# Pair loops of the FFN and expert phases written out for all eight pairs, and the tensor engine's first-pair waits on the set-up of the correction rows rearranged

A Trainium2 kernel in raw Bass, reviewed for correctness before it was run.

## The reference

~~~python
import numpy as np
import jax
import jax.numpy as jnp
def _softmax(x, axis=-1):
    return jax.nn.softmax(x, axis=axis)
def _gelu(x):
    return jax.nn.gelu(x, approximate=True)
def _silu(x):
    return jax.nn.silu(x)
def _sigmoid(x):
    return jax.nn.sigmoid(x)
def _layernorm(x, axis=-1, eps=1e-05):
    m = jnp.mean(x, axis=axis, keepdims=True)
    v = jnp.var(x, axis=axis, keepdims=True)
    return (x - m) / jnp.sqrt(v + eps)
def _scatter_add(tgt, idx, src, axis=0):
    return tgt.at[idx].add(src)
def _segment_sum(src, seg, n):
    return jax.ops.segment_sum(src, seg, n)
kernel_name = 'mk_xattn_ffn_d2_seqx_r2_d22390'
def setup_inputs(seed: int=0):
    np.random.seed(seed)
    _w = jnp.asarray
    def _rec_inputs():
        import jax
        import jax.numpy as jnp
        _rk = jax.random.key(seed)
        x = -0.000125 + 0.9999 * jax.random.normal(jax.random.fold_in(_rk, 1), (16, 256, 2048), jnp.float32)
        _lenS = 256 - jax.random.randint(jax.random.fold_in(_rk, 7), (16,), 0, max(1, 256 // 4) + 1, jnp.int32)
        _lenS2 = 256 - jax.random.randint(jax.random.fold_in(_rk, 8), (16,), 0, max(1, 256 // 4) + 1, jnp.int32)
        _ctx_4096P = jax.random.normal(jax.random.fold_in(_rk, 11), (16, 16, 2048), jnp.float32)
        _ctx_4096c = jax.random.dirichlet(jax.random.fold_in(_rk, 511), 0.3 * jnp.ones((16,), jnp.float32), (16, 256))
        _ctx_4096t = jnp.einsum('bsk,bkd->bsd', _ctx_4096c, _ctx_4096P)
        _ctx_4096t = _ctx_4096t * jax.lax.rsqrt(jnp.mean(jnp.square(_ctx_4096t)) + 1e-12) * 0.953939
        ctx_4096 = -1.52775e-05 + 0.999936 * (_ctx_4096t + 0.3 * jax.random.normal(jax.random.fold_in(_rk, 611), (16, 256, 2048), jnp.float32))
        return (x, ctx_4096)
    x, ctx_4096 = _rec_inputs()
    def _L0_xattn_setup():
        import jax, jax.numpy as jnp
        import numpy as np
        H = 8
        C = 2
        def _autocorrelation(Q, K, V):
            B, L, D = Q.shape
            d = D // H
            q = Q.reshape(B, L, H, d).transpose(0, 2, 1, 3)
            k = K.reshape(B, L, H, d).transpose(0, 2, 1, 3)
            v = V.reshape(B, L, H, d).transpose(0, 2, 1, 3)
            qf = jnp.fft.fft(q, axis=2)
            kf = jnp.fft.fft(k, axis=2)
            corr = jnp.fft.ifft(qf * jnp.conj(kf), axis=2).real
            topk = int(C * np.log(L))
            w, idx = jax.lax.top_k(corr.transpose(0, 1, 3, 2), topk)
            w = jax.nn.softmax(w, axis=-1)
            pos = jnp.arange(L)[:, None]
            out = jnp.zeros_like(v)
            for i in range(topk):
                g = jnp.minimum(idx[:, :, None, :, i] + pos, L - 1)
                out = out + w[:, :, None, :, i] * jnp.take_along_axis(v, g, axis=2)
            return out.transpose(0, 2, 1, 3).reshape(B, L, D)
        key = jax.random.key(seed)
        k1, k2, k3 = jax.random.split(key, 3)
        B, L, D = (16, 256, 2048)
        Q = jax.random.normal(k1, (B, L, D), dtype=jnp.float32)
        K = jax.random.normal(k2, (B, L, D), dtype=jnp.float32)
        V = jax.random.normal(k3, (B, L, D), dtype=jnp.float32)
        return {'Q': Q, 'K': K, 'V': V}
    _L0_xattn_all = _L0_xattn_setup()
    _L0_xattn_in = {k: v for k, v in _L0_xattn_all.items() if k in ()}
    del _L0_xattn_all
    def _L0_ffn_setup():
        import jax, jax.numpy as jnp
        import numpy as np
        RANKS = (8, 16, 32, 64)
        TOPK = 1
        SCALING = 1.0 / 4
        key = jax.random.key(seed)
        ks = jax.random.split(key, 7)
        D_IN, D_OUT, MAX_R, N_RANKS = (2048, 2048, 64, len(RANKS))
        B_, S_ = (4, 1024)
        return {'hidden_states': jax.random.normal(ks[0], (B_, S_, D_IN), jnp.float32), 'W': jax.random.normal(ks[1], (D_OUT, D_IN), jnp.float32) * 0.02, 'b': jax.random.normal(ks[2], (D_OUT,), jnp.float32) * 0.02, 'A': jax.random.normal(ks[3], (MAX_R, D_IN), jnp.float32) * 0.02, 'B': jnp.zeros((D_OUT, MAX_R), jnp.float32) + jax.random.normal(ks[4], (D_OUT, MAX_R), jnp.float32) * 0.02, 'gate_w': jax.random.normal(ks[5], (N_RANKS, D_IN), jnp.float32) * 0.02, 'gate_b': jax.random.normal(ks[6], (N_RANKS,), jnp.float32) * 0.02}
    _L0_ffn_all = _L0_ffn_setup()
    _L0_ffn_in = {k: v for k, v in _L0_ffn_all.items() if k in ('W', 'b', 'A', 'B', 'gate_w', 'gate_b')}
    del _L0_ffn_all
    def _L1_xattn_setup():
        import jax, jax.numpy as jnp
        import numpy as np
        import math
        EPS = 1e-05
        LAMBDA = 0.6
        def _crucial_k(C):
            f = math.floor(LAMBDA * C)
            return f + f % 2
        def _conv1d(y, w):
            return jax.lax.conv_general_dilated(y, w, window_strides=(1,), padding=((3, 3),), dimension_numbers=('NCH', 'OIH', 'NCH'))
        def _norm_active(z, gamma, beta):
            mu = jnp.mean(z, axis=(0, 2), keepdims=True)
            var = jnp.mean((z - mu) ** 2, axis=(0, 2), keepdims=True)
            zn = (z - mu) * jax.lax.rsqrt(var + EPS)
            zn = zn * gamma.reshape(1, -1, 1) + beta.reshape(1, -1, 1)
            return jax.nn.sigmoid(jax.nn.relu(zn))
        key = jax.random.key(seed)
        k1, k2, k3 = jax.random.split(key, 3)
        B, C, L = (32, 128, 2048)
        x = jax.random.normal(k1, (B, C, L), dtype=jnp.float32)
        channel_map = jax.random.normal(k2, (B, C, L), dtype=jnp.float32)
        fan_in = 2 * 7
        bound = 1.0 / math.sqrt(fan_in)
        conv_w = jax.random.uniform(k3, (1, 2, 7), jnp.float32, -bound, bound)
        bn_gamma = jnp.ones((1,), jnp.float32)
        bn_beta = jnp.zeros((1,), jnp.float32)
        return {'x': x, 'channel_map': channel_map, 'conv_w': conv_w, 'bn_gamma': bn_gamma, 'bn_beta': bn_beta}
    _L1_xattn_all = _L1_xattn_setup()
    _L1_xattn_in = {k: v for k, v in _L1_xattn_all.items() if k in ('conv_w', 'bn_gamma', 'bn_beta')}
    del _L1_xattn_all
    def _L1_ffn_setup():
        import jax, jax.numpy as jnp
        import numpy as np
        K_TOP = 8
        key = jax.random.key(seed)
        k1, k2, k3 = jax.random.split(key, 3)
        B, S, H, E = (4, 2048, 2048, 64)
        hidden_states = jax.random.normal(k1, (B, S, H), dtype=jnp.float32)
        router_weight = jax.random.normal(k2, (E, H), dtype=jnp.float32)
        router_bias = jnp.zeros((E,), dtype=jnp.float32)
        expert_bias = jax.random.normal(k3, (E, H), dtype=jnp.float32) * 0.1
        return {'hidden_states': hidden_states, 'router_weight': router_weight, 'router_bias': router_bias, 'expert_bias': expert_bias}
    _L1_ffn_all = _L1_ffn_setup()
    _L1_ffn_in = {k: v for k, v in _L1_ffn_all.items() if k in ('router_weight', 'router_bias', 'expert_bias')}
    del _L1_ffn_all
    return {'x': x, 'ctx_4096': ctx_4096, 'L0_ffn_W': _L0_ffn_in['W'], 'L0_ffn_b': _L0_ffn_in['b'], 'L0_ffn_A': _L0_ffn_in['A'], 'L0_ffn_B': _L0_ffn_in['B'], 'L0_ffn_gate_w': _L0_ffn_in['gate_w'], 'L0_ffn_gate_b': _L0_ffn_in['gate_b'], 'L1_xattn_conv_w': _L1_xattn_in['conv_w'], 'L1_xattn_bn_gamma': _L1_xattn_in['bn_gamma'], 'L1_xattn_bn_beta': _L1_xattn_in['bn_beta'], 'L1_ffn_router_weight': _L1_ffn_in['router_weight'], 'L1_ffn_router_bias': _L1_ffn_in['router_bias'], 'L1_ffn_expert_bias': _L1_ffn_in['expert_bias']}
def reference(x, ctx_4096, L0_ffn_W, L0_ffn_b, L0_ffn_A, L0_ffn_B, L0_ffn_gate_w, L0_ffn_gate_b, L1_xattn_conv_w, L1_xattn_bn_gamma, L1_xattn_bn_beta, L1_ffn_router_weight, L1_ffn_router_bias, L1_ffn_expert_bias):
    import jax
    import jax.numpy as jnp
    def _L0_xattn_ref(Q, K, V):
        import jax, jax.numpy as jnp
        import numpy as np
        H = 8
        C = 2
        def _autocorrelation(Q, K, V):
            B, L, D = Q.shape
            d = D // H
            q = Q.reshape(B, L, H, d).transpose(0, 2, 1, 3)
            k = K.reshape(B, L, H, d).transpose(0, 2, 1, 3)
            v = V.reshape(B, L, H, d).transpose(0, 2, 1, 3)
            qf = jnp.fft.fft(q, axis=2)
            kf = jnp.fft.fft(k, axis=2)
            corr = jnp.fft.ifft(qf * jnp.conj(kf), axis=2).real
            topk = int(C * np.log(L))
            w, idx = jax.lax.top_k(corr.transpose(0, 1, 3, 2), topk)
            w = jax.nn.softmax(w, axis=-1)
            pos = jnp.arange(L)[:, None]
            out = jnp.zeros_like(v)
            for i in range(topk):
                g = jnp.minimum(idx[:, :, None, :, i] + pos, L - 1)
                out = out + w[:, :, None, :, i] * jnp.take_along_axis(v, g, axis=2)
            return out.transpose(0, 2, 1, 3).reshape(B, L, D)
        return _autocorrelation(Q, K, V)
    def _L0_ffn_ref(hidden_states, W, b, A, B, gate_w, gate_b):
        import jax, jax.numpy as jnp
        import numpy as np
        RANKS = (8, 16, 32, 64)
        TOPK = 1
        SCALING = 1.0 / 4
        bsz, seq, d_in = hidden_states.shape
        out = jnp.einsum('bsd,od->bso', hidden_states, W) + b
        x = hidden_states.reshape(-1, d_in)
        scores = x @ gate_w.T + gate_b
        probs = jax.nn.softmax(scores, axis=-1)
        routing_weights, selected = jax.lax.top_k(probs, TOPK)
        routing_weights = routing_weights / jnp.sum(routing_weights, axis=-1, keepdims=True)
        lora_outputs = jnp.stack([x @ A[:r, :].T @ B[:, :r].T for r in RANKS], axis=1)
        sel = jnp.take_along_axis(lora_outputs, selected[:, :, None], axis=1)
        final = jnp.sum(sel * routing_weights[:, :, None], axis=1)
        return out + final.reshape(bsz, seq, -1)
    def _L1_xattn_ref(x, channel_map, conv_w, bn_gamma, bn_beta):
        import jax, jax.numpy as jnp
        import numpy as np
        import math
        EPS = 1e-05
        LAMBDA = 0.6
        def _crucial_k(C):
            f = math.floor(LAMBDA * C)
            return f + f % 2
        def _conv1d(y, w):
            return jax.lax.conv_general_dilated(y, w, window_strides=(1,), padding=((3, 3),), dimension_numbers=('NCH', 'OIH', 'NCH'))
        def _norm_active(z, gamma, beta):
            mu = jnp.mean(z, axis=(0, 2), keepdims=True)
            var = jnp.mean((z - mu) ** 2, axis=(0, 2), keepdims=True)
            zn = (z - mu) * jax.lax.rsqrt(var + EPS)
            zn = zn * gamma.reshape(1, -1, 1) + beta.reshape(1, -1, 1)
            return jax.nn.sigmoid(jax.nn.relu(zn))
        B, C, L = x.shape
        k = _crucial_k(C)
        cm = jnp.moveaxis(channel_map, 1, 2)
        _, topk_idx = jax.lax.top_k(cm, k)
        b_idx = jnp.arange(B)[:, None, None]
        l_idx = jnp.arange(L)[None, :, None]
        mask = jnp.zeros((B, L, C), x.dtype).at[b_idx, l_idx, topk_idx].set(1.0)
        crucial_channels = jnp.moveaxis(mask, 2, 1)
        subcrucial_channels = 1.0 - crucial_channels
        crucial_features = crucial_channels * x
        subcrucial_features = subcrucial_channels * x
        c_max = jnp.max(crucial_features, axis=1, keepdims=True)
        c_avg = jnp.mean(crucial_features, axis=1, keepdims=True) * (C / k)
        s_max = jnp.max(subcrucial_features, axis=1, keepdims=True)
        s_avg = jnp.mean(subcrucial_features, axis=1, keepdims=True) * (C / (C - k))
        crucial_x = jnp.concatenate([c_max, c_avg], axis=1)
        subcrucial_x = jnp.concatenate([s_max, s_avg], axis=1)
        A_S1 = _norm_active(_conv1d(crucial_x, conv_w), bn_gamma, bn_beta)
        A_S2 = _norm_active(_conv1d(subcrucial_x, conv_w), bn_gamma, bn_beta)
        return crucial_features * A_S1 + subcrucial_features * A_S2
    def _L1_ffn_ref(hidden_states, router_weight, router_bias, expert_bias):
        import jax, jax.numpy as jnp
        import numpy as np
        K_TOP = 8
        B, S, H = hidden_states.shape
        E = router_weight.shape[0]
        T = B * S
        flat = hidden_states.reshape(T, H)
        logits = jnp.einsum('th,eh->te', flat, router_weight) + router_bias
        scores = jax.nn.softmax(logits, axis=-1)
        topk_w, topk_idx = jax.lax.top_k(scores, K_TOP)
        w_sum = topk_w.sum(axis=-1, keepdims=True)
        w_dense = jnp.zeros((T, E), dtype=scores.dtype).at[jnp.arange(T)[:, None], topk_idx].add(topk_w)
        bias_mix = jnp.einsum('te,eh->th', w_dense, expert_bias)
        out = flat * w_sum + bias_mix
        return out.reshape(B, S, H)
    x = x + _L0_xattn_ref(_layernorm(x, axis=-1), ctx_4096, ctx_4096)
    x = x + _L0_ffn_ref(_layernorm(x, axis=-1), L0_ffn_W, L0_ffn_b, L0_ffn_A, L0_ffn_B, L0_ffn_gate_w, L0_ffn_gate_b)
    x = x + _L1_xattn_ref(_layernorm(x, axis=-1), ctx_4096, L1_xattn_conv_w, L1_xattn_bn_gamma, L1_xattn_bn_beta)
    x = x + _L1_ffn_ref(_layernorm(x, axis=-1), L1_ffn_router_weight, L1_ffn_router_bias, L1_ffn_expert_bias)
    return x
_drawn_inputs = setup_inputs
def setup_inputs(seed=0):
    import zlib
    import numpy as np
    out = dict(_drawn_inputs(seed))
    spreads = {'L1_ffn_router_bias': (0.0, 2.0)}
    factors = {'L0_ffn_b': 4.682, 'L0_ffn_gate_b': 30.389}
    for name, (base, spread) in spreads.items():
        noise = np.random.default_rng([zlib.crc32(name.encode()), seed]).standard_normal(out[name].shape)
        drawn = base * np.exp(spread * noise) if base else spread * noise
        out[name] = jnp.asarray(drawn.astype(out[name].dtype))
    for name, factor in factors.items():
        out[name] = (out[name] * factor).astype(out[name].dtype)
    return out
~~~

## The kernel before

This version passed the check below.

Parts that the change does not touch are left out, as marked.

~~~python
import math
import numpy as np
import concourse.bass as bass
from concourse import mybir
from concourse.alu_op_type import AluOpType as ALU
from contextlib import ExitStack
FP32 = mybir.dt.float32
FP16 = mybir.dt.float16
BF16 = mybir.dt.bfloat16
UINT8 = mybir.dt.uint8
ACT = mybir.ActivationFunctionType
AX = mybir.AxisListType
P = 128
EPS = 1e-5
W_SCALE = 64.0
def dft_constants(L):
    F, mid = L // 2, (L - 1) / 2
    t = np.arange(L)[:, None].astype(np.float64)
    f = np.arange(F)[None, :].astype(np.float64)
    u = mid - t
    even, odd = 2 * np.pi * f / L, np.pi * (2 * f + 1) / L
    cos_e, sin_e = np.cos(even * u), np.sin(even * u)
# ... lines 23 to 38 left out
def time_of_column(L):
    return np.concatenate([np.arange(L - 1, L // 2, -1), np.arange(L // 2 + 1)])
def counted(eng, n):
    return n if isinstance(n, int) else eng.snap(eng.to_reg(n))
def attention_phase(nc, x, ctx, xT, dft, x1, x1_squares, wT, w_rows, w_split, w_sums, w_cols, ctx_pairs, x_first, c_first, ident, vl, v_twice, last_squares, x_in2, c_in2, sums_out):
    NB, L, D = x.shape
    TT = L // P
    CW = 512
    CH = D // CW
    CT = CW // P
    TOPK = int(2 * np.log(L))
    STEPS = 2 * CH
    ITS = NB // 2
    LAST = NB * CH
    NEG = -3.0e38
    BW = wT.shape[1] * (wT.shape[0] // P) // LAST
    GB = STEPS // 2
    assert wT.shape[1] == GB * BW
    PIECES = 2
    MIRROR = ((P - 1, L), (0, L), (0, P), (P, L))
    AFTER_CX, AFTER_S, AFTER_F, AFTER_XT, AFTER_T, AFTER_I = 4, 5, 6, 7, 7, 8
    stack = ExitStack()
    sb = lambda name, shape, dt=FP32: stack.enter_context(nc.sbuf_tensor(name, shape, dt))
    pb = lambda name, shape: stack.enter_context(nc.psum_tensor(name, shape, FP32))
    sems = []
    def sem(name):
        sems.append(nc.alloc_semaphore(name))
        return sems[-1]
    with stack:
# ... lines 68 to 124 left out
        N_CONST = 5
# ... lines 126 to 322 left out
        def _(pe):
# ... lines 324 to 328 left out
            def step(it, k):
# ... lines 330 to 332 left out
                if f is not None:
# ... lines 334 to 339 left out
                    if least(f, 2):
                        pe.wait_ge(ze_mul, 2 * (f - 1))
                    elif f == 1:
                        pe.wait_ge(k_sb, 1)
                    folded(by, m_e, ce[kk % 2], k_mm)
                    pe.wait_ge(eo_ok, f + 1)
                    if least(f, 2):
                        pe.wait_ge(zo_mul, 2 * (f - 1))
                    elif f == 1:
                        pe.wait_ge(v_sb, 1)
                    folded(bz, m_o, ce[kk % 2], v_mm, 2)
# ... lines 351 to 633 left out
def ffn_phase(nc, x1, x1_squares, w_split, w_sums, w_cols, loraT, bias, gateT, gate_b, ctxT, ident_d, xn3, rows3, masks, feat, keep, bad, flag, gate_tiles, gate_in, conv_w, gamma, beta, x_first, c_first, x_in_first, c_in, sums_out):
    NPAIR, _, KT, T = x1.shape
    L = T // 2
    D = KT * P
    OT = KT
    R = loraT.shape[0]
    OG = w_split.shape[1]
    NG = gateT.shape[1] // KT - R
    GC = R + NG + 2
    XS, WS = R + NG, R + NG + 1
    MH, ML, CH_, CL, SL = R, R + 1, R + 2, R + 3, R + 32
    RANKS = (8, 16, 32, 64)
    QT = T // P
    LAG, RING = 2, 4
    WR, WQ = 8, 4
    CR = 8
    NCH, CK = 4, KT // 4
    GT, GU = 4, 8
    NGRP = KT // GT
    MOVES = (1.0, 0.8, 0.5, 0.35)
    COUNTS = len(MOVES) + 1
    WINDOW = 16
    FRAC = keep / L
# ... lines 657 to 660 left out
    TOKENS_PER_STD = L * math.exp(-z * z / 2) / math.sqrt(2 * math.pi)
    AIM = 2.0 * (keep - WINDOW // 2) - L
    NEG = -3.0e38
    CHUNK_UNITS = 2 * CK
    UNITS = 2 * KT
    SAMPLE = L // 2
    stack = ExitStack()
    sb = lambda name, shape, dt=FP32: stack.enter_context(nc.sbuf_tensor(name, shape, dt))
    sems = []
    def sem(name):
        sems.append(nc.alloc_semaphore(name))
        return sems[-1]
    with stack:
# ... lines 674 to 692 left out
        gmean = sb("gmean", [P, GC])
        wc = sb("w_cols_in", [P, KT // 2, OT // OG, 2])
        wcs, wsum = sb("w_sums_in", [P, OT, w_sums.shape[1] // OT]), sb("w_sums_col", [P, OT])
        bs, bsd, bsum = sb("lora_sum", [R, 1]), sb("lora_diag", [R, R]), sb("lora_sums", [P, R])
# ... lines 697 to 702 left out
        eps = sb("eps2", [P, 1])
        red2, red3 = sb("red2", [P, T]), sb("red3", [P, T])
        r2, r3 = sb("r2", [P, T]), sb("r3", [P, T])
        gsb = sb("gates_sb", [GC, T])
        m2, m2b, v2, std, rt = (sb(n, [P, QT]) for n in ("mean2", "mean2_bias", "var2", "std2", "rstd2"))
        ls, cc = sb("lora_out_sum", [P, QT]), sb("shift3", [P, QT])
        m3 = [sb(f"mean3_{i}", [P, QT]) for i in range(2)]
        s3, r3t = sb("std3", [P, QT]), sb("rstd3", [P, QT])
        low, lb = sb("low", [P, QT, R]), sb("low_b", [P, QT, R])
        ta, tb = sb("low_hi", [P, QT, 2, R], FP16), sb("low_rest", [P, QT, P], FP16)
        sf = [sb(f"sf{i}", [P, L])[:] for i in range(2)]
        mx = sb("mx", [P, QT])
        sc, nb = sb("sc", [P, QT, NG]), sb("nb", [P, QT, NG])
        ar_a, ar_b = sb("ar_a", [P, T], FP16), sb("ar_b", [P, T], FP16)
        unread = sb("unread", [P, 2, L], BF16)
        cf = [sb(f"cf{i}", [P, L]) for i in range(4)]
        fp = sb("feat_pair", [P, 4, 2, KT])
        acc = [stack.enter_context(nc.psum_tensor(f"acc{i}", [P, T], FP32)) for i in range(RING)]
        ps_t, ps_r, ps_g, ps_b = (stack.enter_context(nc.psum_tensor(n, [P, 512], FP32)) for n in ("ps_t", "ps_r", "ps_g", "ps_b"))
        raw = ps_t[:, 0:QT * GC].rearrange("p (q r) -> p q r", q=QT)
        w_rows = [ps_g, acc[2], acc[3], ps_b]
        sq2 = ps_t[:, QT * GC:QT * GC + QT]
        x_in = [x_in_first, [sem(f"x1_in1_{c}") for c in range(NCH)]]
        w_in = [sem(f"w_in{i}") for i in range(WR)]
        x_out = [[sem(f"xn3_out{i}_{c}") for c in range(NCH)] for i in range(2)]
        m_out = [sem(f"mask_out{i}") for i in range(2)]
        (k_in, spread_ok, wcs_ok, wsum_mm, cw_ok, gsum_mm, gmean_ok, gc_ok, g_hi, g_lo, bs_ok, bs_mm, bsum_ok, aug_hi, s_hi, aug_ok, id_ok, r_in, k_set, hi_ok, lo_ok, low2_ok, sq_ok, part_ok, sqsum_ok, fold_ok,
         g_mm, gsb_ok, t_mm, tok_ok, var2_ok, std2, rt_ok, rb_mm, r2_ok, sc_ok, low_ok, ready_ok, low_t, arhs_ok, w_used, out_mm, ev_ok, x2_ok,
         st3_mm, std3, r3t_ok, rb3_mm, r3_ok, xn3_ok, cmax_ok, smax_ok, csum_ok, xsum_ok,
         feat_ok, row_out, flag_mm, flag_ok, bn_ok, std_ok, guess_ok, off_ok, sign_ok, fin_ok, cut_ok, top_ok, kth_ok, mask_ok, bad_ok) = map(sem, (
             "k2_in", "w_sums_spread", "w_sums_ok", "w_sums_mm", "w_cols_ok", "gsum_mm", "gmean_ok", "g_centred", "g_hi", "g_lo", "lora_sum_ok", "lora_sum_mm", "lora_sums_ok", "aug_hi", "s_hi", "aug_ok", "ident16_ok", "red2_in", "k2_set", "x_hi", "x_lo", "x_lo2", "sq_ok", "part_ok", "sqsum_ok", "sq_fold",
             "g_mm", "gates_sb_ok", "tokens_mm", "token_ok", "var2_ok", "std2", "rstd2_ok", "r2_mm", "r2_ok", "sc_ok", "low_ok", "arhs_ready", "low_t", "arhs_ok", "w_used", "out_mm", "ev_ok", "x2_ok",
             "st3_mm", "std3", "rstd3_ok", "r3_mm", "r3_ok", "xn3_ok", "cmax_ok", "smax_ok", "csum_ok", "xsum_ok",
             "feat_ok", "row_out", "flag_mm", "flag_ok", "bn_ok", "std_ok", "guess_ok", "off_ok", "sign_ok", "fin_ok", "cut_ok", "top_ok", "kth_ok", "mask_ok", "bad_ok"))
        again = []
        block = stack.enter_context(nc.Block())
        SC_STEPS = 6
        N_IN = 128
        N_SET = 7 + WINDOW
        TOKENS = 15
        NORM3 = {2 + 2 * c: c for c in range(NCH)}
        FEAT = 4
        POOL_LOW = 2
        SUMS3 = {7: 0, 9: 1, 13: 2, 15: 3}
        AHEAD, BEFORE = 2 * GT, GT + 2
        def pairs(eng, pair, tail):
            pair(0, 0, 0)
            pair(1, 1, 0)
            if NPAIR > 4:
                with eng.Fori(1, NPAIR // 2 - 1) as it:
                    pair(2 * it, 0, it)
                    pair(2 * it + 1, 1, it)
            if NPAIR > 2:
                pair(NPAIR - 2, 0, NPAIR // 2 - 1)
                pair(NPAIR - 1, 1, NPAIR // 2 - 1)
            tail(NPAIR, 0, NPAIR // 2)
        least = lambda i, n: not isinstance(i, int) or i >= n
        first = lambda i: not least(i, 1)
        is_last = lambda i: isinstance(i, int) and i == NPAIR - 1
        ended = lambda i: isinstance(i, int) and i == NPAIR
        def mask_steps(i, s, u, o):
            if first(i) and o in (1, 4):
                return (i, s, u, BEFORE + o + (o > 1)), (i, s, u, BEFORE + o + (o > 1) + 1)
            if first(i) and o < AHEAD:
                return (i, s, u, BEFORE + o + (o > 1) + (o > 4)),
            if o < KT - AHEAD:
                return (i, s, u, o + AHEAD),
            if not is_last(i) or o < KT - AHEAD + GT:
                return (i + 1, 1 - s, u + s, o - AHEAD),
            return ()
        def square_at(i, c):
            return NCH * i + c
        @block.sync
        def _(sp):
            def load_w(o, c):
                n = (WQ * o + c) % WR
                sp.dma_start(ws[n][:].rearrange("p k a n -> p (k a n)"), w_split[o // OG, o % OG, :, c * CK:(c + 1) * CK, :, :].rearrange("p k a n -> p (k a n)")).then_inc(w_in[n], 16)
            for c in range(WQ):
                load_w(0, c)
            sp.dma_start(g32[:, :, 0:R + NG], gateT.rearrange("p (k r) -> p k r", k=KT)).then_inc(k_in, 16)
            sp.dma_start(wc[:], w_cols.rearrange("p (i c j) -> p i c j", c=OT // OG, j=2)).then_inc(k_in, 16)
            sp.dma_start(wcs[:], w_sums.rearrange("p (o q) -> p o q", o=OT)).then_inc(k_in, 16)
            sp.dma_start(bcol[:], bias).then_inc(k_in, 16)
            sp.dma_start(ident[:], ident_d).then_inc(k_in, 16)
            for h in range(2):
                sp.dma_start(xr[1][h * R:(h + 1) * R, OT // OG:2 * OT // OG, :], loraT.rearrange("r (c n) -> r c n", n=T)).then_inc(k_in, 16)
            sp.dma_start(gb[:], gate_b.partition_broadcast(P)).then_inc(k_in, 16)
            for c in range(WQ):
                load_w(1, c)
            sp.dma_start(red2[:], x1_squares[0, :, :]).then_inc(r_in, 16)
            def pair(i, s, u):
                for o in range(OT):
                    if o == 8 and not is_last(i):
                        sp.wait_ge(t_mm, i + 1)
                        if isinstance(i, int) and i == NPAIR - 2:
                            sp.wait_ge(sums_out[1], 16 * NPAIR)
                        sp.dma_start(red2[:], x1_squares[bass.ds(i + 1, 1), :, :].rearrange("a p t -> p (a t)")).then_inc(r_in, 16)
                    for c in range(WQ):
                        n = WQ * o + c
                        if n >= WR or not first(i):
                            sp.wait_ge(w_used, WQ * OT * i + n - WR + 1)
# ... lines 804 to 844 left out
                    pool.tensor_tensor(xl[:, k, :], xr[s][:, k, :], xh[:, k, :], ALU.subtract).then_inc(low2_ok, 1)
            def load_next(i, o):
                if not (o + GT >= KT and is_last(i)) and not ended(i):
                    first_tile = o - o % GT
                    for j in range(2):
                        n = first_tile + 2 * (o % GT - 2) + j
                        n_mask = counted(pool, 2 * (KT * i + n - GT + 1))
                        pool.wait_ge(k_set, N_SET)
                        pool.wait_ge(mask_ok, n_mask)
                        load_ctx(i + (n + GT) // KT, (n + GT) % KT)
            def norm3(i, s, o):
                if not first(i) and o in NORM3:
                    scale3(i, s, NORM3[o])
            def pair(i, s, u):
                for o in range(OT):
                    if o == 12 and not is_last(i):
                        low_part(i + 1, 1 - s)
                    norm3(i, 1 - s, o)
                    for im, _, _, om in mask_steps(i, s, u, o):
                        if (om >= GT or not first(im)) and om % GT >= 2:
                            load_next(im, om)
            pairs(pool, pair, lambda i, s, u: None)
        @block.tensor
        def _(pe):
            def setup():
                pe.wait_ge(k_in, N_IN)
                pe.wait_ge(k_set, N_SET)
                pe.wait_ge(cw_ok, 2)
                for k in range(KT):
                    mm = pe.matmul(ps_t[:, 0:GC], ones[:], g32[:, k, :], start=k == 0, stop=k == KT - 1)
                mm.then_inc(gsum_mm, 1)
                pe.wait_ge(spread_ok, OT // OG)
                for c in range(OT // OG):
                    pe.matmul(w_rows[c][:], ones[:], xr[1][:, c, :], start=True, stop=True).then_inc(wsum_mm, 1)
                pe.wait_ge(bs_ok, 3)
                pe.matmul(ps_r[:, 0:R], ones[0:R, :], bsd[:], start=True, stop=True)
                pe.matmul(ps_r[:, R:R + 1], ones[:], bcs[:], start=True, stop=True).then_inc(bs_mm, 1)
            def main(i, o, between={}):
                b = o % RING
                def arrived(c):
                    n = WQ * o + c
                    pe.wait_ge(w_in[n % WR], 16 * (WQ * OT // WR) * i + 16 * (n // WR + 1))
                def product(k, a, x, start):
                    return pe.matmul(acc[b][:], ws[(WQ * o + k // CK) % WR][:, k % CK, a, :], x[:, k, :], start=start, stop=False)
                if o >= RING or not first(i):
                    pe.wait_ge(x2_ok, OT * i + o - RING + 1)
                if o == 0:
                    for k in range(KT):
                        if k % CK == 0:
                            arrived(k // CK)
                            pe.wait_ge(hi_ok, NCH * i + k // CK + 1)
                        product(k, 0, xh, k == 0)
                        product(k, 1, xh, False)
                    for k in range(KT):
                        c = k // CK
                        if k % CK == 0 and c >= POOL_LOW:
                            pe.wait_ge(low2_ok, (NCH - POOL_LOW) * i + c - POOL_LOW + 1)
                        elif k % CK == 0:
                            pe.wait_ge(lo_ok, POOL_LOW * i + c + 1)
                        mm = product(k, 0, xl, False)
                        if k % CK == CK - 1:
                            mm.then_inc(w_used, 1)
                else:
                    for k in range(KT):
                        if k in between:
                            between[k]()
                        if k % CK == 0:
                            arrived(k // CK)
                        for a, x in ((0, xh), (1, xh), (0, xl)):
                            mm = product(k, a, x, k == 0 and a == 0 and x is xh)
                        if k % CK == CK - 1:
                            mm.then_inc(w_used, 1)
            def correct(i, s, o):
                if o == 0:
                    if first(i):
                        pe.wait_ge(s_hi, 2 * (OT // OG))
                        pe.wait_ge(aug_hi, 2)
                    pe.wait_ge(arhs_ok, 2 * (i + 1))
                pe.matmul(acc[o % RING][:], aug_a[:, o * P:(o + 1) * P], ar_a[:], start=False, stop=False)
                pe.matmul(acc[o % RING][:], aug_b[:, o * P:(o + 1) * P], ar_b[:], start=False, stop=True).then_inc(out_mm, 1)
            def gates(i):
                if first(i):
                    pe.wait_ge(g_lo, 1)
                    pe.wait_ge(aug_ok, OT // OG + 1)
                else:
                    pe.wait_ge(arhs_ok, 2 * i)
                for k in range(KT):
                    for x, g in ((xh, gh), (xh, gl), (xl, gh)):
                        mm = pe.matmul(ps_g[0:GC, :], g[:, k, :], x[:, k, :], start=k == 0 and x is xh and g is gh, stop=k == KT - 1 and x is xl)
                mm.then_inc(g_mm, 1)
            def tokens(i):
                n_gates, n_used = counted(pe, i + 1), counted(pe, i)
                pe.wait_ge(r_in, 16 * (i + 1))
                pe.wait_ge(k_set, N_SET)
                pe.wait_ge(gsb_ok, n_gates)
                if first(i):
                    pe.wait_ge(gmean_ok, 1)
                else:
                    pe.wait_ge(k_set, N_SET)
                    pe.wait_ge(ready_ok, n_used)
                for q in range(QT):
                    pe.transpose(raw[:, q, :], gsb[:, q * P:(q + 1) * P], ident[0:GC, 0:GC])
                for q in range(QT):
                    mm = pe.matmul(sq2[:, q:q + 1], red2[:, q * P:(q + 1) * P], ones[:, 0:1], start=True, stop=True)
                mm.then_inc(t_mm, 1)
            def rows(src, done):
                for q in range(QT):
                    mm = pe.matmul(ps_r[:, q * P:(q + 1) * P], src[:, q:q + 1].broadcast_to([P, P]), ident[:], start=True, stop=True)
                mm.then_inc(done, 1)
            def corrections(i):
                pe.wait_ge(rt_ok, i + 1)
                if first(i):
                    pe.wait_ge(bsum_ok, 2)
                elif least(i, 2):
                    pe.wait_ge(r3_ok, i - 1)
                rows(rt, rb_mm)
                pe.wait_ge(ready_ok, i + 1)
                if first(i):
                    pe.wait_ge(id_ok, 1)
                for q in range(QT):
                    pe.matmul(ps_g[:, q * P:(q + 1) * P], ta[:, q, :, :].rearrange("p w r -> p (w r)"), ident16[:], start=True, stop=True)
                for q in range(QT):
                    mm = pe.matmul(ps_b[:, q * P:(q + 1) * P], tb[:, q, :], ident16[:], start=True, stop=True)
                mm.then_inc(low_t, 1)
            def stats3(i):
                pe.wait_ge(part_ok, NCH * i)
                pe.wait_ge(r2_ok, i + 1)
                for q in range(QT):
                    mm = pe.matmul(ps_r[:, q:q + 1], red3[:, q * P:(q + 1) * P], ones[:, 0:1], start=True, stop=True)
                mm.then_inc(st3_mm, 1)
# ... lines 975 to 987 left out
            def pair(i, s, u):
                for o in range(OT):
                    if o == LAG + 1:
                        main(i, o, {5 + 3 * first(i): lambda: corrections(i), 11 + 3 * first(i): lambda: correct(i, s, 0)})
                    elif o == LAG and first(i):
                        main(i, o, {8: lambda: tokens(i)})
                    else:
# ... lines 995 to 1015 left out
        def _(act):
            lora = xr[1][:, OT // OG:2 * OT // OG, :].rearrange("p c n -> p (c n)")
            def square(at, src, c):
                if isinstance(at, int) and at == 0:
# ... lines 1020 to 1097 left out
            def store_rows(i, s):
                act.wait_ge(std3, i)
                with nc.allow_non_contiguous_dma(reason="a value per token"):
                    act.dma_start(rows3[0:1, bass.ds(i - 1, 1), :].rearrange("r a (q p) -> p (r a q)", p=P), m3[s][:]).then_inc(row_out, 16)
                    act.dma_start(rows3[1:2, bass.ds(i - 1, 1), :].rearrange("r a (q p) -> p (r a q)", p=P), s3[:]).then_inc(row_out, 16)
            def load_x1(i, s, u, c):
                if first(i):
                    act.wait_ge(wsum_mm, OT // OG)
                    act.wait_ge(aug_hi, 2)
                    act.wait_ge(aug_ok, OT // OG + 1)
                    act.wait_ge(bs_ok, 3)
                else:
# ... lines 1110 to 1172 left out
            def tail(i, s, u):
# ... lines 1174 to 1180 left out
                for o in range(KT // 2):
                    sums(i, 1 - s, o)
                    if o < KT // 2 - 2 and o % 2:
                        store_x(i, 1 - s, (o + 1) // 2)
                    elif o == 0:
                        store_x(i, 1 - s, 0)
                act.wait_ge(feat_ok, NPAIR)
# ... lines 1188 to 1213 left out
        def _(dve):
            lora = xr[1][:, OT // OG:2 * OT // OG, :].rearrange("p c n -> p (c n)")
            def setup():
                dve.wait_ge(k_in, N_IN)
# ... lines 1218 to 1228 left out
                dve.wait_ge(wcs_ok, 1)
                for c in range(OT // OG):
                    dve.tensor_tensor(xr[1][:, c, :].rearrange("p (j n) -> p j n", j=OG), ident[:].unsqueeze(1).broadcast_to([P, OG, P]), wsum[:, c * OG:(c + 1) * OG].unsqueeze(2).broadcast_to([P, OG, P]), ALU.mult).then_inc(spread_ok, 1)
            def setup_sums():
                dve.wait_ge(gsum_mm, 1)
# ... lines 1234 to 1238 left out
                dve.wait_ge(k_set, N_SET)
                for c in range(OT // OG):
                    n = slice(c * T, (c + 1) * T)
                    dve.wait_ge(wsum_mm, c + 1)
                    dve.tensor_scalar(aug_b[MH:ML + 1, n], w_rows[c][MH:ML + 1, :], -1.0, None, ALU.mult).then_inc(s_hi, 1)
                    dve.tensor_scalar(aug_b[SL:SL + 1, n], w_rows[c][SL:SL + 1, :], -1.0, None, ALU.mult).then_inc(s_hi, 1)
                    dve.wait_ge(s_hi, 2 * c + 2)
                    dve.scalar_tensor_tensor(aug_b[SL:SL + 1, n], w_rows[c][SL:SL + 1, :], -1.0, aug_b[SL:SL + 1, n], ALU.mult, ALU.subtract).then_inc(aug_ok, 1)
                    if c == 0:
                        dve.wait_ge(g_hi, 1)
# ... lines 1249 to 1252 left out
                dve.wait_ge(aug_hi, 1)
                dve.scalar_tensor_tensor(aug_a[R:P, :], lora[R:P, :], W_SCALE, aug_a[R:P, :], ALU.mult, ALU.subtract).then_inc(aug_ok, 1)
            def chunk_sums(i, c):
                at = NCH * i + c
# ... lines 1257 to 1480 left out
            def step(i, s, u, o):
# ... lines 1482 to 1503 left out
                if is_last(i) and o == 12:
                    chunk_sums(i, 2)
                elif o in SUMS3 and not (is_last(i) and o > 12):
                    chunk_sums(i, SUMS3[o])
                for im, sm, um, om in masked[:1]:
# ... lines 1509 to 1559 left out
def exact_masks_phase(nc, ctx_in_time, xn3, masks, feat, again, keep):
    NPAIR, _, KT, T = ctx_in_time.shape
    L = T // 2
    NEG = -3.0e38
    FULL, REST = keep // 8, keep % 8
    ROUNDS = FULL + (REST > 0)
    TAKES = 2 * (2 * ROUNDS + (REST > 0))
    FEATURES = 6
    H = L // 2
    MARKS = L - H
    stack = ExitStack()
    sb = lambda name, shape, dt=FP32: stack.enter_context(nc.sbuf_tensor(name, shape, dt))
    sems = []
    def sem(name):
        sems.append(nc.alloc_semaphore(name))
        return sems[-1]
    with stack:
        c, x = sb("ctx_e", [P, T]), sb("xn3_e", [P, T])
        left = sb("left", [P, T])
# ... lines 1579 to 1589 left out
        def _(sp):
            sp.wait_ge(set_ok, 1)
            with sp.If(again[0] > 0):
                with sp.Fori(0, NPAIR) as i, sp.Fori(0, KT) as n:
                    tile = lambda ap: ap[bass.ds(i, 1), :, bass.ds(n, 1), :].rearrange("a p k t -> p (a k t)")
                    n_before, n_masks = counted(sp, KT * i + n), counted(sp, MARKS * (KT * i + n) + MARKS)
# ... lines 1596 to 1604 left out
        def _(dve):
            dve.wait_ge(set_ok, 1)
            with dve.If(again[1] > 0):
                with dve.Fori(0, NPAIR) as i, dve.Fori(0, KT) as n:
                    at = KT * i + n
                    done = TAKES * at
# ... lines 1611 to 1655 left out
def gates_and_experts_phase(nc, feat, gate_tiles, gate_in, shift_d, keep, xn3, rows3, masks, att, routerT, router_b, expert_b, tail_rows, out):
    NPAIR, _, KT, T = xn3.shape
    L = T // 2
    D = KT * P
    QT = T // P
    E = routerT.shape[1]
    A = E + 2
    B = A + 1
    NCH = 4
    CK = KT // NCH
    HK = 2
    NH = KT // HK
    CH = CK // HK
    TOP = 8
    RING = 3
    STEPS = 14 + 2 * QT
    stack = ExitStack()
    sb = lambda name, shape, dt=FP32: stack.enter_context(nc.sbuf_tensor(name, shape, dt))
    pb = lambda name, shape: stack.enter_context(nc.psum_tensor(name, shape, FP32))
    sem = lambda name: stack.enter_context(nc.semaphore(name))
    with stack:
# ... lines 1677 to 1684 left out
        eb = sb("eb", [B, D])
        pick = sb("pick", [B, P])
        rb, rsum = sb("rb", [P, E]), sb("rsum", [P, E])
        ones, eps = sb("ones3", [P, P]), sb("eps3", [P, 1])
        lgs, wds = sb("lgs", [A, T]), [sb(f"wds{i}", [B, T]) for i in range(2)]
        a1 = [sb(f"a1_{i}", [P, T]) for i in range(2)]
        mean, msq, r4 = sb("mean4", [P, QT]), sb("msq4", [P, QT]), sb("r4", [P, QT])
        mx, ws, rw = sb("mx4", [P, QT]), sb("ws4", [P, QT]), sb("rw4", [P, QT])
        lt, sc, lm = sb("lt", [P, QT, E]), sb("sc4", [P, QT, E]), sb("lm", [P, QT, E])
        top = sb("top4", [P, QT, TOP])
        wd = sb("wd", [P, QT, A])
        lw, rw_ps, dev, up = pb("lw", [P, 512]), pb("rw_ps", [P, 512]), pb("dev3", [P, 512]), pb("up", [P, HK, T])
        po = [pb(f"po{i}", [P, T]) for i in range(RING)]
        cw, gm, bt, ident = gate_tiles
        _, _, NB, J = feat.shape
        G = J // 2
        W = 2 * P
        N = NB * G * W
        TAPS = 7
        PAD = TAPS // 2
        assert NB * G == P
        flat = lambda v: v[:].rearrange("p k t -> p (k t)")
        fy = flat(ost[0])[:, 0:8 * P].rearrange("p (q h b g) -> p q h b g", q=4, h=2, b=NB)
        z = flat(ost[0])[:, 8 * P:8 * P + 2 * W].rearrange("p (c w) -> p c w", c=2)
        zz = flat(ost[0])[:, 8 * P + 2 * W:8 * P + 3 * W]
        shift = flat(ost[2])[:, 0:2 * P].rearrange("p (e w) -> p e w", e=2)
        y = flat(ost[1])[:, 0:4 * (W + 2 * PAD)].rearrange("p (q w) -> p q w", q=4)
        zs, mu, var, rs = sb("z_sum", [P, 2]), sb("z_mu", [P, 2]), sb("z_var", [P, 2]), sb("z_rs", [P, 2])
        yt = up[:].rearrange("p k (a w) -> p (k a) w", w=W)
        halo = po[0][:, 0:8 * PAD].rearrange("p (e q w) -> p e q w", e=2, q=4)
        tot = po[1][:, 0:4]
        back = po[2][:].rearrange("p (c h w) -> p c h w", c=2, h=2)
        raw = rw_ps[:, 0:QT * A].rearrange("p (q e) -> p q e", q=QT)
        x_in = [[sem(f"x3_in{i}_{c}") for c in range(NCH)] for i in range(2)]
        mk_in, s3_in, m3_in = ([sem(f"{n}{i}") for i in range(2)] for n in ("mk3_in", "s3_in", "m3_in"))
        stored = [sem(f"out_stored{i}") for i in range(NCH)]
        (k_in, k_set, rsum_mm, rsum_ok, g_ok, dev_mm, u_ok, x3_ok, sq_ok, half_ok, sq0_mm, lg_mm, lg_ok, tr_mm, step_ok, var_ok, std_ok, arg_ok, exp_ok, wd_ok,
         wt_mm, wds_ok, ab_mm, a1_ok, prod_ok, bias_mm, out_ok) = map(sem, (
             "k3_in", "k3_set", "rsum_mm", "rsum_ok", "g3_ok", "dev3_mm", "u3_ok", "x3_ok", "sq3_ok", "sq3_half", "sq0_mm", "lg_mm", "lg_ok", "tr_mm", "step_ok", "var4_ok", "std4_ok", "arg_ok", "exp_ok", "wd_ok",
             "wt3_mm", "wds_ok", "ab_mm", "a1_ok", "prod_ok", "bias_mm", "out_ok"))
        (shift_in, fy_ok, y_mm, y_ok, halo_mm, halo_ok, tap_ok, sum_ok, mu_mm, mu_ok, cen_ok, zsq_ok, zvar_mm, zstd_ok,
         rs_ok, sc_ok, bn_ok, sig_ok, back_mm, a2_ok, att_ok) = map(sem, (
             "shift_in", "fy_ok", "y_mm", "y_ok", "halo_mm", "halo_ok", "tap_ok", "z_sum_ok", "mu_mm", "mu_ok", "cen_ok", "zsq_ok", "zvar_mm", "zstd_ok",
             "zrs_ok", "zsc_ok", "zbn_ok", "sig_ok", "back_mm", "a2_ok", "att_ok"))
        block = stack.enter_context(nc.Block())
        def pairs(eng, pair, tail):
            pair(0, 0, 0)
            pair(1, 1, 0)
            if NPAIR > 4:
                with eng.Fori(1, NPAIR // 2 - 1) as it:
                    pair(2 * it, 0, it)
                    pair(2 * it + 1, 1, it)
            if NPAIR > 2:
                pair(NPAIR - 2, 0, NPAIR // 2 - 1)
                pair(NPAIR - 1, 1, NPAIR // 2 - 1)
            tail()
        is_last = lambda i: isinstance(i, int) and i == NPAIR - 1
        least = lambda i, n: not isinstance(i, int) or i >= n
        @block.sync
        def _(sp):
            def load_masks(i, s):
                sp.dma_start(mk[s][:], masks[bass.ds(i, 1), :, :, :].rearrange("a p k t -> p (a k) t")).then_inc(mk_in[s], 16)
                sp.dma_start(s3[s][:], rows3[1:2, bass.ds(i, 1), :].rearrange("r a t -> r (a t)")).then_inc(s3_in[s], 16)
            sp.dma_start(shift, shift_d).then_inc(shift_in, 16)
            sp.dma_start(rt[:, :, 0:E], routerT.rearrange("(k p) e -> p k e", p=P)).then_inc(k_in, 16)
            sp.dma_start(rb[:], router_b.partition_broadcast(P)).then_inc(k_in, 16)
            sp.dma_start(eb[0:E, :], expert_b).then_inc(k_in, 16)
            sp.dma_start(eb[E:B, :], tail_rows[:, 0:D]).then_inc(k_in, 16)
            sp.dma_start(pick[E:B, :], tail_rows[:, D:D + P]).then_inc(k_in, 16)
            def store(i, c):
                sp.dma_start(out[bass.ds(i, 1), :, c * CK:(c + 1) * CK, :].rearrange("a p k t -> p (a k) t"), ost[c][:]).then_inc(stored[c], 16)
            def load_means(i, s):
                sp.dma_start(wds[s][A:B, :], rows3[0:1, bass.ds(i, 1), :].rearrange("r a t -> r (a t)")).then_inc(m3_in[s], 16)
            def load_x(i, s, c):
                k = slice(c * CK, (c + 1) * CK)
                sp.dma_start(xr[s][:, k, :], xn3[bass.ds(i, 1), :, k, :].rearrange("a p k t -> p (a k) t")).then_inc(x_in[s][c], 16)
            def pair(i, s, u):
                load_means(i, s)
                if not is_last(i):
                    if least(i, 1):
                        n_gates = counted(sp, NH * i)
                        sp.wait_ge(k_in, 80)
                        sp.wait_ge(u_ok, n_gates)
                    load_masks(i + 1, 1 - s)
                for c in range(NCH):
                    if not is_last(i):
                        if least(i, 1):
                            n_used = counted(sp, NH * (i - 1) + CH * (c + 1))
                            sp.wait_ge(k_in, 80)
                            sp.wait_ge(prod_ok, n_used)
                        load_x(i + 1, 1 - s, c)
                    if least(i, 1):
                        n_out = counted(sp, KT * (i - 1) + CK * (c + 1))
                        sp.wait_ge(k_in, 80)
                        sp.wait_ge(out_ok, n_out)
                        store(i - 1, c)
            def tail():
                for c in range(NCH):
                    sp.wait_ge(out_ok, KT * (NPAIR - 1) + CK * (c + 1))
                    store(NPAIR - 1, c)
                for c in range(NCH):
# ... lines 1786 to 1826 left out
        def _(pe):
# ... lines 1828 to 1858 left out
            def bias(i, s, u, k):
                if k >= RING:
                    pe.wait_ge(out_ok, KT * (i - 1) + k - RING + 1)
                elif least(i, 2):
                    pe.wait_ge(out_ok, KT * (i - 1))
                if k == 0:
# ... lines 1865 to 1873 left out
            def squares(i, c):
# ... lines 1875 to 1877 left out
                if c == NCH - 1:
                    mm.then_inc(lg_mm, 1)
                elif c == 0:
                    mm.then_inc(sq0_mm, 1)
            def weights(i, s):
# ... lines 1883 to 1926 left out
        def _(act):
# ... lines 1928 to 1950 left out
            def squares(i, s, c):
                act.wait_ge(x3_ok, NH * i + CH * (c + 1))
                if c == NCH - 1:
                    act.wait_ge(sq0_mm, i + 1)
                elif least(i, 1):
                    act.wait_ge(lg_mm, i)
                act.activation(sq[c % (NCH - 1)][:], xr[s][:, c * CK:(c + 1) * CK, :], ACT.Square).then_inc(sq_ok, 1)
# ... lines 1958 to 2140 left out
def autocorrelation_lora_ffn_channel_attention_experts(nc, t):
    NB, L, D = t["x"].shape
    KEEP = int(np.floor(0.6 * L))
    KEEP += KEEP % 2
    pairs_shape = (NB // 2, P, D // P, 2 * L)
    scratch = lambda name, shape, dt=FP32: nc.dram_tensor(name, shape, dt, kind="Internal").ap()
# ... lines 2147 to 2154 left out
    sb = lambda name, shape, dt=FP32: stack.enter_context(nc.sbuf_tensor(name, shape, dt))
    sem = lambda name: stack.enter_context(nc.semaphore(name))
    with stack:
# ... lines 2158 to 2165 left out
        with nc.sbuf_tensor("x_first", [P, D // P, 2 * L], FP32) as x_first, nc.sbuf_tensor("c_first", [P, 8, 2 * L], FP32) as c_first, \
                nc.sbuf_tensor("x1_squares1", [P, L], FP32) as last_squares:
# ... lines 2168 to 2173 left out
def layouts(x, ctx_4096, L0_ffn_W, L0_ffn_b, L0_ffn_A, L0_ffn_B, L0_ffn_gate_w, L0_ffn_gate_b, L1_xattn_conv_w, L1_xattn_bn_gamma,
            L1_xattn_bn_beta, L1_ffn_router_weight, L1_ffn_router_bias, L1_ffn_expert_bias):
    NB, L, D = x.shape
# ... lines 2177 to 2199 left out
def kernel(**inputs):
    import concourse.bacc as bacc
    from concourse.bass_utils import run_bass_kernel_spmd
    nc = bacc.Bacc("TRN2", target_bir_lowering=False, num_devices=1)
    arrays = {n: np.ascontiguousarray(a) for n, a in layouts(**{n: np.asarray(a) for n, a in inputs.items()}).items()}
    t = {n: nc.dram_tensor(n, a.shape, FP32, kind="ExternalInput").ap() for n, a in arrays.items()}
    NB, L, D = arrays["x"].shape
    t["out_pairs"] = nc.dram_tensor("out_pairs", (NB // 2, P, D // P, 2 * L), FP32, kind="ExternalOutput").ap()
# ... lines 2208 to 2213 left out
~~~

## The change

The two `pairs` drivers become plain Python loops, so every pair index is a constant and no engine pays for loop registers or a back edge. In the FFN phase the first pair's gate product no longer waits for the whole set-up of `aug_a` and `aug_b`. It waits only until the vector engine has finished with the one PSUM bank it will overwrite. The remaining conditions move to the first instruction that needs each: `main(0, 2)` for the borrowed accumulator banks and `correct(0, s, 0)` for the correction rows.

~~~diff
--- before.py
+++ after.py
@@ -745,17 +745,10 @@
         POOL_LOW = 2
         SUMS3 = {7: 0, 9: 1, 13: 2, 15: 3}
         AHEAD, BEFORE = 2 * GT, GT + 2
         def pairs(eng, pair, tail):
-            pair(0, 0, 0)
-            pair(1, 1, 0)
-            if NPAIR > 4:
-                with eng.Fori(1, NPAIR // 2 - 1) as it:
-                    pair(2 * it, 0, it)
-                    pair(2 * it + 1, 1, it)
-            if NPAIR > 2:
-                pair(NPAIR - 2, 0, NPAIR // 2 - 1)
-                pair(NPAIR - 1, 1, NPAIR // 2 - 1)
+            for i in range(NPAIR):
+                pair(i, i % 2, i // 2)
             tail(NPAIR, 0, NPAIR // 2)
         least = lambda i, n: not isinstance(i, int) or i >= n
         first = lambda i: not least(i, 1)
         is_last = lambda i: isinstance(i, int) and i == NPAIR - 1
@@ -887,8 +880,10 @@
                 def product(k, a, x, start):
                     return pe.matmul(acc[b][:], ws[(WQ * o + k // CK) % WR][:, k % CK, a, :], x[:, k, :], start=start, stop=False)
                 if o >= RING or not first(i):
                     pe.wait_ge(x2_ok, OT * i + o - RING + 1)
+                elif o == 2:
+                    pe.wait_ge(aug_ok, OT // OG)
                 if o == 0:
                     for k in range(KT):
                         if k % CK == 0:
                             arrived(k // CK)
@@ -917,16 +912,17 @@
             def correct(i, s, o):
                 if o == 0:
                     if first(i):
                         pe.wait_ge(s_hi, 2 * (OT // OG))
+                        pe.wait_ge(aug_ok, OT // OG + 1)
                         pe.wait_ge(aug_hi, 2)
                     pe.wait_ge(arhs_ok, 2 * (i + 1))
                 pe.matmul(acc[o % RING][:], aug_a[:, o * P:(o + 1) * P], ar_a[:], start=False, stop=False)
                 pe.matmul(acc[o % RING][:], aug_b[:, o * P:(o + 1) * P], ar_b[:], start=False, stop=True).then_inc(out_mm, 1)
             def gates(i):
                 if first(i):
                     pe.wait_ge(g_lo, 1)
-                    pe.wait_ge(aug_ok, OT // OG + 1)
+                    pe.wait_ge(aug_ok, 1)
                 else:
                     pe.wait_ge(arhs_ok, 2 * i)
                 for k in range(KT):
                     for x, g in ((xh, gh), (xh, gl), (xl, gh)):
@@ -1727,17 +1723,10 @@
              "shift_in", "fy_ok", "y_mm", "y_ok", "halo_mm", "halo_ok", "tap_ok", "z_sum_ok", "mu_mm", "mu_ok", "cen_ok", "zsq_ok", "zvar_mm", "zstd_ok",
              "zrs_ok", "zsc_ok", "zbn_ok", "sig_ok", "back_mm", "a2_ok", "att_ok"))
         block = stack.enter_context(nc.Block())
         def pairs(eng, pair, tail):
-            pair(0, 0, 0)
-            pair(1, 1, 0)
-            if NPAIR > 4:
-                with eng.Fori(1, NPAIR // 2 - 1) as it:
-                    pair(2 * it, 0, it)
-                    pair(2 * it + 1, 1, it)
-            if NPAIR > 2:
-                pair(NPAIR - 2, 0, NPAIR // 2 - 1)
-                pair(NPAIR - 1, 1, NPAIR // 2 - 1)
+            for i in range(NPAIR):
+                pair(i, i % 2, i // 2)
             tail()
         is_last = lambda i: isinstance(i, int) and i == NPAIR - 1
         least = lambda i, n: not isinstance(i, int) or i >= n
         @block.sync
~~~

## The check

The check is the build for the chip, then a run in the instruction-level simulator with its race detector on. The run must end, and the outputs must be finite and agree with the reference within bounds. The ways it can end:

A. it passes
B. a data race: two accesses to the same memory (SBUF, PSUM or DRAM) that nothing orders, a PSUM bank conflict among them
C. a semaphore race: a wait that different increments can meet, or an increment or clear that is not ordered with a wait and can change what the wait sees
D. deadlock or hang: instructions wait on each other for ever, whether the build finds the cycle, the simulator stops, or the run times out
E. NaN or inf turns up in an output or on the way
F. wrong values: finite, but they differ from the reference by more than the check allows
G. a read of memory that was never written or still holds another tile's data, or an access out of bounds
H. the build refuses the kernel: no space, an operand or instruction that the hardware rules do not allow, or a check of the builder such as low-precision accumulation
I. the chip stops the program with an error

## The review, before the run

**Waits on `aug_ok`, the riskiest edit.** OT = 16 and OG = 4, so OT // OG = 4. In the code shown, only the vector engine raises `aug_ok`. It does so once per c = 0..3 after the last read of `w_rows[c]`, and a fifth time after the low part of `aug_a`. At c the incrementing instruction follows `dve.wait_ge(s_hi, 2 * c + 2)`, so both earlier reads of that bank are complete. The total of 5 matches `OT // OG + 1`, and one in-order engine makes every threshold unambiguous.

The banks are `w_rows = [ps_g, acc[2], acc[3], ps_b]`. Each is [128, 512] fp32, one whole bank, and the eight PSUM tensors fill the eight banks.
- `ps_g` (c = 0): its next writer is `gates(0)`, now behind `aug_ok >= 1`. That is exactly the release of this bank. The vector engine may still be reading `acc[2]`, `acc[3]` or `ps_b`, which are other banks, so there is no collision.
- `acc[2]` (c = 1): its next writer is `main(0, 2)`. For i = 0 and o = 2 the first condition, `o >= RING or not first(i)`, is false, so `elif o == 2` runs and waits for 4. The call that passes `tokens` in `between` goes through the same function.
- `acc[3]` (c = 2): `main(0, 3)` follows in program order on the tensor engine.
- `ps_b` (c = 3): it is next written in `corrections(0)`, called inside `main(0, 3)`, after the same wait for 4.
- `acc[0]` and `acc[1]` are not borrowed, so `main(0, 0)` and `main(0, 1)` need nothing here.

**`aug_a` and `aug_b`.** The first reader is `correct(0, s, 0)`, which now waits for `s_hi` 8, `aug_ok` 5 and `aug_hi` 2. Later calls follow in order. `gates` reads only `gh`, `gl`, `xh` and `xl`, and keeps `g_lo`.

**Others that leaned on the old wait.** The `lora` staging in `xr[1][:, 4:8]` is still read when `aug_ok` is 4. Its overwriter, `load_x1`, has its own `act.wait_ge(aug_ok, OT // OG + 1)`, with `wsum_mm` and `bs_ok`. `ps_t` is guarded by `gmean_ok` and `ps_r` by `bsum_ok`, both unchanged.

**Deadlock.** The fifth increment needs `gsum_mm`, four `wsum_mm`, `g_hi` and `aug_hi >= 1`. The old `gates(0)` already waited for it and completed. The new code asks for less there and the same later, so it adds no cycle.

**Unrolling.** NB = 16 gives NPAIR = 8. The old sequence was 0, 1, then `it` = 1, 2 giving 2..5, then 6, 7. The slot was 0 for even and 1 for odd pairs, and u was 0,0,1,1,2,2,3,3. `pair(i, i % 2, i // 2)` reproduces every triple.
- `least(i, n)` was true for loop indices; for integers 2..5 it is true for the thresholds shown, 1 and 2. `first`, `is_last`, `ended` and the `NPAIR - 2` test are false for 2..5, as before.
- In `mask_steps`, `u + s` equals `(i + 1) // 2`, the next pair's u.
- `counted` returns integers unchanged, and `bass.ds` with integers was already used for pairs 0, 1, 6 and 7.
- Thresholds repeat the old values, and the largest were already immediates in pairs 6 and 7. For example, `main(1, 0)` waits for `x2_ok` 16 − 4 + 1 = 13, the release of `acc[0]` from o = 12.
- Code size grows from six pair bodies to eight, while the executed work is unchanged.

**Ordering formerly lent by a loop edge.** Boundaries 1→2, 3→4 and 5→6 used to cross a branch. 0→1, 2→3 and 6→7 were already straight-line under the same semaphores with the slots mirrored, so hidden reliance on a branch is unlikely.

**Numerics and shapes.** No operand, dtype or arithmetic order changes.

**Least trusted.** The place is the hidden part of the tensor engine's `pair`, which positions `gates(0)`, together with any hidden reader that used `g_mm` as proof that all of `aug_ok` had arrived. The visible consumers each have their own wait.

A 89%, B 5%, C 1%, D 2%, E 0.5%, F 1%, G 0.5%, H 1%, I 0%.

Forecast: A

## The result

The version passed the check. It also gave the right result on a Trainium2 chip.

## An earlier try

An earlier version of this change failed with a data race:

~~~text
PsumBankConflict: PSUM bank conflict (core 0): PE WRITE(acc2) and the earlier DVE READ(acc2) both use PSUM bank 2, partitions 64-95, and nothing orders them: the earlier instruction is DVE instruction #2147 and engine PE is only synchronized with DVE instructions through #2146. Two engines may not access one 2048-byte PSUM bank within the same 32-partition quadrant at the same time, reads included and whether or not their bytes overlap (here partitions 64-65 on DVE and 0-127 on PE): the bank is one single-ported RAM per partition and the hardware does not arbitrate. On trn2 the NEFF runs to completion and NRT reports TRAINIUM_NC_ERROR_TYPE_PSUM_COLLISION (NRT_EXEC_COMPLETED_WITH_ERR, code 1004), a colliding read can return corrupted data and a colliding Activation or DVE write is mostly dropped; measured for every pairing of a PE write, an Activation read or write and a DVE read or write in one block, clean across quadrants and across banks. Order the two with a semaphore wait, or put them on different banks. (neuron-cc's scheduler fences such pairs, in a pass concourse does not run; Tile serializes the accesses to each PSUM bank.)
[cut]
~~~

From that version to this one:

~~~diff
--- before.py
+++ after.py
@@ -875,18 +875,20 @@
             def main(i, o, between={}):
                 b = o % RING
                 def arrived(c):
                     n = WQ * o + c
                     pe.wait_ge(w_in[n % WR], 16 * (WQ * OT // WR) * i + 16 * (n // WR + 1))
                 def product(k, a, x, start):
                     return pe.matmul(acc[b][:], ws[(WQ * o + k // CK) % WR][:, k % CK, a, :], x[:, k, :], start=start, stop=False)
                 if o >= RING or not first(i):
                     pe.wait_ge(x2_ok, OT * i + o - RING + 1)
+                elif o == 2:
+                    pe.wait_ge(aug_ok, OT // OG)
                 if o == 0:
                     for k in range(KT):
                         if k % CK == 0:
                             arrived(k // CK)
                             pe.wait_ge(hi_ok, NCH * i + k // CK + 1)
                         product(k, 0, xh, k == 0)
                         product(k, 1, xh, False)
                     for k in range(KT):
                         c = k // CK
~~~

## Which parts matter

Each of these was run through the same check:

- the change without its part at lines 891 to 891 (from `if o == 0:`) of the kernel before: failed with a data race ("PsumBankConflict: PSUM bank conflict (core 0): PE WRITE(acc2) and the earlier DVE READ(acc2) both use PSUM bank 2, partitions 64-95, and nothing orders them: the earlier instruction is DVE instruction #2147 and engine PE is only synchronized with DVE instructions through #2146. Two engines may not access one 2048-byte PSUM bank within the same 32-partition quadrant at the same time, reads included and whether or not their bytes overlap (here partitions 64-65 on DVE and 0-127 on PE): the bank is one single-ported RAM per partition and the hardware does no")
- the change without its part at lines 921 to 921 (from `pe.wait_ge(aug_hi, 2)`) of the kernel before: passed the check
- the change without its part at lines 928 to 928 (from `pe.wait_ge(aug_ok, OT // OG + 1)`) of the kernel before: passed the check

## Why

**Bank of `acc[2]`.** This is the decisive place.
- The vector engine borrows it as `w_rows[1]`, since `w_rows = [ps_g, acc[2], acc[3], ps_b]`.
- The tensor engine's next write there is the first product of `main(0, 2)`. For that call `o >= RING or not first(i)` is false, so the `x2_ok` wait is skipped.
- The new `elif o == 2:` with `pe.wait_ge(aug_ok, OT // OG)` fills the gap. OT // OG is 4. The loop over c raises `aug_ok` once per trip, after that trip's last read of `w_rows[c]`. A value of 4 therefore means all four borrowed banks have been read.

**What the failures show.** The earlier try, and the run without this part, failed with the same `PsumBankConflict` on `acc2`.
- The unordered read was on "partitions 64-65". That fits `w_rows[c][MH:ML + 1, :]` in trip c = 1, with MH = R and ML = R + 1, if R is 64 as the reference's A suggests.
- The tensor engine was "only synchronized with DVE instructions through #2146", and the read was #2147. Lowering the wait in `gates(0)` to 1 covers trip c = 0 and leaves c = 1 open.
- Which instruction #2146 is cannot be told, because lines follow the c = 0 increment that are left out.

**Bank of `ps_g`.** `gates(0)` overwrites `w_rows[0]`, and `pe.wait_ge(aug_ok, 1)` waits for exactly the last read of it. Keeping the old wait for 5 there also passed, so the lowered threshold is not needed for correctness; its gain in time is not shown.

**Banks of `acc[3]` and `ps_b`.** `main(0, 3)` and the `corrections(0)` inside it come after `main(0, 2)` in the tensor engine's order, so its wait for 4 covers them too. A threshold of 2 at o == 2 would release only `ps_g` and `acc[2]`; `acc[3]` would then depend on another wait, such as the one for `gsb_ok` in `tokens(0)`, whose increments are left out (not run).

**`aug_a` and `aug_b`.** `correct(0, s, 0)` now has `pe.wait_ge(aug_ok, OT // OG + 1)`. The run without it passed. There the wait for 4 in `main(0, 2)` still covers the `aug_b` writes behind the first four increments; some other wait must order the fifth, the write of `aug_a[R:P, :]`, before the reads. The visible candidates are `arhs_ok` in `correct`, the waits for `gsb_ok` and `gmean_ok` in `tokens(0)`, and the waits in `corrections(0)`. Their increments are in lines left out, so the evidence does not say which one does it. The explicit wait states the dependence directly.

**No new cycle.** Five increments of `aug_ok` meet thresholds 1, 4 and 5. The version as a whole ended, which settles it for this shape.

**Unrolled pairs.** With NPAIR = 8, `pair(i, i % 2, i // 2)` gives the same triples as the old peeled and looped form. An error in slot could have loaded or read the wrong buffer; most uses of u are in lines left out (not run). No run isolates the unrolling. It was also in the earlier try, whose report names one conflict, on `acc2`, and that report is cut.

## On a chip

The version gave the right result on a Trainium2 chip, so for that run the question is answered by the result shown. By the Trainium skill's PSUM page the hardware does not arbitrate a bank collision and raises an error. One right run on a chip could still owe something to timing; the evidence for the semaphore order is the race detector's pass. Whether straight-line code for eight pairs runs faster than the loops is supported by nothing shown.

## The review in hindsight

The forecast was right. The deciding step was the list of four borrowed banks, each matched to its next tensor-engine writer. For `acc[2]` the review noted that the `x2_ok` wait is skipped for i = 0, "so `elif o == 2` runs and waits for 4". Both failing runs break at exactly that place.

Two points remain. For `aug_a` and `aug_b` the review rested on the new wait for 5 in `correct`, which was sound; the run without it passed, so in this version other waits order them too. "The new code asks for less there and the same later" assumes that `gates(0)` stands before `main(0, 2)`. The lines that place it are left out, and the race that appeared once its wait was weakened supports that order. The review did name that position as its least trusted place.

## What to carry to other kernels

When a wait is lowered, list everything the old threshold covered, not only the buffer the waiting instruction touches: here a wait in `gates` also released accumulator banks used by a later product. For PSUM borrowed during set-up, find the next access to each bank by any other engine, read or write, and an increment raised when the last access before it is complete. Pay special attention to first trips, where the ordinary reuse wait is skipped. A wait whose removal still passes may be covered by another path, so find that path before relying on it.
